# A change to a kernel

A Trainium2 kernel in Tile for eight cores. Each change is traced through the code before it is run; then its result is given, and at the end why.

## The inputs

From the reference program:

~~~python
kernel_name = 'mk_adaln_d1_jaxref_r8_506a92'
~~~

The reference program's inputs, by name, type and shape, before any split over the cores:

~~~text
L0_attn_x: bfloat16 [4, 512, 128]
L0_attn_wq: bfloat16 [128, 1024]
L0_attn_wk: bfloat16 [128, 256]
L0_attn_wv: bfloat16 [128, 256]
L0_attn_wr: bfloat16 [128, 64]
L0_attn_wo: bfloat16 [1024, 128]
L0_ffn_w_router: bfloat16 [128, 8]
L0_ffn_w_up: bfloat16 [7, 128, 512]
L0_ffn_w_gate: bfloat16 [7, 128, 512]
L0_ffn_w_down: bfloat16 [7, 512, 128]
L0_ffn_ws_up: bfloat16 [128, 512]
L0_ffn_ws_gate: bfloat16 [128, 512]
L0_ffn_ws_down: bfloat16 [512, 128]
L0_c: bfloat16 [4, 128]
L0_wmod: bfloat16 [128, 768]
~~~

## The kernel

This version passes the check below. Parts that the changes do not touch are left out, as marked.

~~~python
import math
from contextlib import ExitStack
import numpy as np
import concourse.bass as bass
from concourse import mybir
from concourse.kernels import custom_comms
DT = mybir.dt
F32, F16, BF16, F32R = DT.float32, DT.float16, DT.bfloat16, DT.float32r
ACT = mybir.ActivationFunctionType
ALU = mybir.AluOpType
AX = mybir.AxisListType
MAGIC = 12582912.0
# ... lines 13 to 25 left out
def kernel(tc, ins, outs):
# ... lines 27 to 50 left out
    with ExitStack() as es:
        cst = es.enter_context(tc.sbuf_pool(name="cst", bufs=1))
        dram = es.enter_context(tc.tile_pool(name="dram", bufs=1, space=bass.MemoryType.DRAM))
        at = es.enter_context(ExitStack())
        psW = at.enter_context(tc.psum_pool(name="psW", bufs=1))
        psS = at.enter_context(tc.psum_pool(name="psS", bufs=3))
        psR = at.enter_context(tc.psum_pool(name="psR", bufs=1))
        psO = at.enter_context(tc.psum_pool(name="psO", bufs=2))
# ... lines 59 to 62 left out
        def ps(pool, tag, shape=(128, 512), dt=F32):
            return pool.tile(list(shape), dt, name=tag, tag=tag)
        xb = cst.tile([128, 4, 128], BF16, name="xb")
        nc.sync.dma_start(out=xb[:], in_=x_in[0].rearrange("(t p) e -> p t e", p=128))
        cc = cst.tile([128, 1], BF16, name="cc")
        nc.scalar.dma_start(out=cc[:], in_=ins["L0_c"][:, :].rearrange("o e -> e o"))
        wmod = cst.tile([128, 768], BF16, name="wmod")
        nc.scalar.dma_start(out=wmod[:], in_=ins["L0_wmod"][:, :])
        k32 = cst.tile([128, 224], F32, name="k32")
# ... lines 72 to 76 left out
        wqs = cst.tile([128, 512], BF16, name="wqs")
        nc.sync.dma_start(out=wqs[:], in_=ins["L0_attn_wq"][:, :])
        wks = cst.tile([128, 128], BF16, name="wks")
        nc.sync.dma_start(out=wks[:], in_=ins["L0_attn_wk"][:, :])
        wvs = cst.tile([128, 128], BF16, name="wvs")
        nc.sync.dma_start(out=wvs[:], in_=ins["L0_attn_wv"][:, :])
        wos = cst.tile([128, 8, 128], BF16, name="wos")
# ... lines 84 to 101 left out
        def load_wd():
            for e in range(8):
                src = ins["L0_ffn_w_down"][e] if e < 7 else ins["L0_ffn_ws_down"][:, :]
                nc.sync.dma_start(out=wd[:, e], in_=src.rearrange("(c p) e -> p c e", p=128))
        id32 = k32[:, 0:128]
        theta = k32[:, 128:129]
        kma = k32[:, 129:130]
        kmb = k32[:, 130:131]
        halfpi = k32[:, 131:132]
        epsc = k32[:, 132:133]
        magc = k32[:, 133:134]
        id16 = k16[:, 0:128]
        neg16 = k16[:, 384:512]
        throw = k32[:, 136:168]
        tri16 = k16[:, 128:256]
        one16 = k16[:, 256:384]
        modc = cst.tile([128, 6], F32, name="modc")
        opc = cst.tile([128, 6], F32, name="opc")
# ... lines 120 to 122 left out
        def layernorm(wk1, src, nt, tag):
            st = wk1.tile([128, nt, 6], F32, name=tag + "st")
            mv = wk1.tile([128, nt, 2], F32, name=tag + "mv")
            sd = wk1.tile([128, nt], F32, name=tag + "sd")
            rs = wk1.tile([128, nt], F32, name=tag + "rs")
            nm = wk1.tile([128, nt], F32, name=tag + "nm")
            xn = wk1.tile([128, nt, 128], F32, name=tag + "xn")
            for t in range(nt):
                nc.vector.bn_stats(out=st[:, t, :], in_=src[:, t, :])
            for t in range(nt):
                nc.vector.bn_aggr(out=mv[:, t, :], in_=st[:, t, :])
            nc.scalar.activation(out=sd[:], in_=mv[:, :, 1], func=ACT.Sqrt, bias=epsc)
            nc.vector.reciprocal(out=rs[:], in_=sd[:])
            nc.vector.scalar_tensor_tensor(
                out=nm[:], in0=mv[:, :, 0], scalar=-1.0, in1=rs[:], op0=ALU.mult, op1=ALU.mult
            )
            for t in range(nt):
                nc.vector.tensor_scalar(
                    out=xn[:, t, :], in0=src[:, t, :], scalar1=rs[:, t : t + 1],
                    scalar2=nm[:, t : t + 1], op0=ALU.mult, op1=ALU.add,
                )
            return xn
        def transpose_mod(wk1, pt, xn, nt, ica, isa, tag, wkh=None, eng_l=nc.vector):
            for t in range(nt):
                nc.tensor.transpose(pt[:, t * 128 : (t + 1) * 128], xn[:, t, :], id32)
            n = nt * 128
            h32 = wk1.tile([128, n], F32, name=tag + "h32")
            hh = (wkh or wk1).tile([128, n], F16, name=tag + "hh")
            hl = (wkh or wk1).tile([128, n], F16, name=tag + "hl")
            nc.vector.tensor_scalar(
                out=h32[:], in0=pt[:, 0:n], scalar1=opc[:, ica : ica + 1], scalar2=modc[:, isa : isa + 1],
                op0=ALU.mult, op1=ALU.add,
            )
            nc.scalar.copy(out=hh[:], in_=h32[:])
            eng_l.tensor_tensor(out=hl[:], in0=h32[:], in1=hh[:], op=ALU.subtract)
            return h32, hh, hl
        if True:
            wkA = at.enter_context(tc.sbuf_pool(name="wkA", bufs=1))
            rq = at.enter_context(tc.sbuf_pool(name="rq", bufs=1))
            pre = ExitStack()
            wk1 = pre.enter_context(tc.sbuf_pool(name="wk1", bufs=1))
            rp = wk1
            qktt = []
            for i in range(2):
# ... lines 167 to 327 stand in the diff
                nc.scalar.activation(out=C, in_=w, func=ACT.Abs)
                nc.scalar.activation(out=C, in_=C, func=ACT.Sin, scale=-TWO_PI, bias=halfpi)
            def rope_tiles():
                return rq.tile([128, 2, 2, 512], F32R, name="stg", bufs=1)
            def rope_proj(p, dst, c0, n):
                for lh in range(2):
                    for i, hx in enumerate((hh, hl)):
                        nc.tensor.matmul(
                            out=dst[:, lh, 0:n], lhsT=wqd[:, p, lh].rearrange("p a b f -> p (a b f)"),
                            rhs=hx[:, c0 : c0 + n], start=(i == 0), stop=(i == 1),
                        )
            def rope_q(p, stg, pq, c0, n):
                C, S = cs[:, p, 0, c0 : c0 + n], cs[:, p, 1, c0 : c0 + n]
                ta = rq.tile([128, 2, n], F32, name=f"ta{n}", bufs=1)
                tb = rq.tile([128, 2, n], F32, name=f"tb{n}", bufs=1)
                q = stg[:, 0, :, c0 : c0 + n]
                for lh in range(2):
                    nc.vector.tensor_tensor(out=tb[:, lh, :], in0=pq[:, 1 - lh, 0:n], in1=S, op=ALU.mult)
                if n == 512:
                    for lh in range(2):
                        nc.vector.tensor_tensor(out=ta[:, lh, :], in0=pq[:, lh, 0:n], in1=C, op=ALU.mult)
                else:
                    nc.vector.tensor_tensor(
                        out=ta[:], in0=pq[:, :, 0:n], in1=C.unsqueeze(1).to_broadcast([128, 2, n]), op=ALU.mult
                    )
                nc.vector.tensor_tensor(out=q[:, 0, :], in0=ta[:, 0, :], in1=tb[:, 0, :], op=ALU.subtract)
                nc.vector.tensor_tensor(out=q[:, 1, :], in0=ta[:, 1, :], in1=tb[:, 1, :], op=ALU.add)
            tk = [rq.tile([128, 512], F32, name=f"tk{i}", bufs=1) for i in range(4)]
            def kparts(p):
                kv = p // 2
                return kk[:, kv, 0, :], kk[:, kv, 1, :], cs[:, p, 0, :], cs[:, p, 1, :]
            def rope_k_pool(p, stg, i):
                klo, khi, C, S = kparts(p)
                if i == 0:
                    nc.gpsimd.tensor_tensor(out=tk[0][:], in0=khi, in1=S, op=ALU.mult)
                elif i == 1:
                    nc.gpsimd.tensor_tensor(out=tk[1][:], in0=klo, in1=S, op=ALU.mult)
                elif i == 2:
                    nc.gpsimd.tensor_tensor(out=tk[2][:], in0=khi, in1=C, op=ALU.mult)
                else:
                    nc.gpsimd.tensor_tensor(out=stg[:, 1, 1, :], in0=tk[1][:], in1=tk[2][:], op=ALU.add)
            def rope_k_dve(p, stg):
                klo, khi, C, S = kparts(p)
                nc.vector.tensor_tensor(out=tk[3][:], in0=klo, in1=C, op=ALU.mult)
                nc.vector.tensor_tensor(out=stg[:, 1, 0, :], in0=tk[3][:], in1=tk[0][:], op=ALU.subtract)
            def rope_mask(p, eng=nc.sync, dst=None):
                eng.dma_start(
                    out=qktt[p % 2 if dst is None else dst][64:69].bitcast(F32),
                    in_=mk_d[20 * p : 20 * p + 20].rearrange("(r c) a n -> c a r n", c=5),
                )
            def rope_dma(p, stg, rs, eng=nc.sync, dst=None):
                qkt = qktt[p % 2 if dst is None else dst]
                for r in rs:
                    for lh in range(2):
                        eng.dma_start(
# ... lines 383 to 467 stand in the diff
            for ci, ch in enumerate(CHUNKS):
                o = QB[ci]
                for t_, jb in ch:
                    base[t_, jb] = o
                    o += 512 - 128 * jb
            PVORDER = [(0, 0), (0, 1), (0, 3), (1, 0), (1, 1), (1, 3), (0, 2), (1, 2)]
            Ps, Ys = {}, {}
            acc = wkA.tile([128, 4, 128], F32, name="acc")
            def view(P, o0, step, cnt):
                v = P[:].rearrange("p (a b) -> p a b", b=128)
                i0, k = o0 // 128, step // 128
                return v[:, i0 : i0 + k * (cnt - 1) + 1 : k, :]
# ... lines 480 to 485 left out
            def qk(u, ci):
                p, r = divmod(u, 4)
                s = r % 2
                if ci == 0:
                    Ps[u] = rp.tile([128, 2560], F32R, name="P", bufs=3)
                P = Ps[u]
                qt = qktt[p % 2]
                sp = ps(psS, "sc")
# ... lines 494 to 508 left out
            def pvm(u, lo, hi):
                p, r = divmod(u, 4)
                s, kv = r % 2, p // 2
                if lo == 0:
                    pos_[u] = ps(psO, "po")
                po, P = pos_[u], Ps[u]
# ... lines 515 to 522 left out
            def evac(u):
                p, r = divmod(u, 4)
                h, s = 2 * p + r // 2, r % 2
                po = pos_.pop(u)
# ... lines 527 to 537 left out
            def wo_mm(u, ts):
                p, r = divmod(u, 4)
                h, s = 2 * p + r // 2, r % 2
                if u not in pw_:
                    pw_[u] = psW.tile([128, 2, 512], F32, name="pw", tag="pw")
                kd = 65 if s == 0 else 128
                for t in ts:
                    nc.tensor.matmul(
                        out=pw_[u][:, t // 2, (t % 2) * 130 : (t % 2) * 130 + 130],
                        lhsT=Ys[u][0:kd, t * 128 : (t + 1) * 128], rhs=wor[s][0:kd, h, :], start=True, stop=True,
                    )
            def combine(u):
                p, r = divmod(u, 4)
                h, s = 2 * p + r // 2, r % 2
                pw = pw_.pop(u)
                Ys.pop(u)
                cf = rp.tile([128, 2, 2], F32, name="cf", bufs=2)
                den = pw[:, :, 0:260].rearrange("p a (b c) -> p a b c", c=130)[:, :, :, 128]
                nc.vector.reciprocal(out=cf[:], in_=den)
                nc.vector.tensor_tensor(
                    out=cf[:], in0=cf[:], in1=ww[:, h, s, :].rearrange("p (a b) -> p a b", b=2), op=ALU.mult
                )
                for t in range(4):
                    src = pw[:, t // 2, (t % 2) * 130 : (t % 2) * 130 + 128]
                    sc_ = cf[:, t // 2, t % 2 : t % 2 + 1]
                    if u == 0:
                        nc.vector.tensor_scalar(out=acc[:, t, :], in0=src, scalar1=sc_, scalar2=None, op0=ALU.mult)
                    else:
# ... lines 566 to 585 stand in the diff
                ngb = rp.tile([128, 128], BF16, name="ngb", bufs=1)
                nc.vector.tensor_copy(out=idb_[:], in_=id16)
                nc.vector.tensor_scalar(out=ngb[:], in0=tri16, scalar1=-1e30, scalar2=None, op0=ALU.mult)
                for p in range(4):
                    st_ = rope_tiles()
                    for i in range(4):
                        rope_k_pool(p, st_, i)
                    for k in range(2):
                        pq = psR.tile([128, 2, 256], F32, name="pr", tag="pr")
                        rope_proj(p, pq, 256 * k, 256)
                        rope_q(p, st_, pq, 256 * k, 256)
                    rope_k_dve(p, st_)
                    rope_mask(p, nc.gpsimd, 1)
                    rope_dma(p, st_, range(4), nc.gpsimd, 1)
                    for r in range(4):
                        s_ = r % 2
                        for qt in range(4):
                            n = 128 * (qt + 1)
                            sx = psW.tile([128, 2, 512], F32, name="pw", tag="pw")
                            for t_ in range(2):
                                nc.tensor.matmul(
                                    out=sx[:, t_, 0:n], lhsT=qktt[1][:, 0, r, n - 128 : n],
                                    rhs=qktt[1][:, 1, r - s_ + t_, 0:n], start=True, stop=False, skip_group_check=True,
                                )
                                nc.tensor.matmul(
                                    out=sx[:, t_, n - 128 : n], lhsT=idb_[:], rhs=ngb[:], start=False, stop=True,
                                    skip_group_check=True,
                                )
                            nc.vector.tensor_reduce(
                                out=mx[:, 16 * qt + 4 * p + r : 16 * qt + 4 * p + r + 1], in_=sx[:, :, 0:n],
                                op=ALU.max, axis=AX.XY,
                            )
                nc.vector.tensor_scalar(out=mx[:], in0=mx[:], scalar1=-1.0, scalar2=None, op0=ALU.mult)
                pt = psR.tile([128, 2, 256], F32, name="pr", tag="pr")
                nc.tensor.matmul(out=pt[0:64, 0, 0:128], lhsT=mx[:], rhs=id32, start=True, stop=True)
                mt = rp.tile([64, 128], F32, name="mt", bufs=1)
                nc.vector.tensor_copy(out=mt[:], in_=pt[0:64, 0, 0:128])
                rows = mk_d[:].rearrange("(u c) a n -> u c a n", c=5)
                for qt in range(4):
                    nc.gpsimd.dma_start(
                        out=rows[:, 4, 0, 128 * qt : 128 * qt + 128], in_=mt[16 * qt : 16 * qt + 16, :]
                    )
            unsafe = nc.values_load(
                flag[0:1, 0:1],
# ... lines 630 to 646 stand in the diff
                    if live and k < 2:
                        pq = psR.tile([128, 2, 256], F32, name="pr", tag="pr")
                        rope_proj(np_, pq, 256 * k, 256)
                        if k == 0:
                            stg = rope_tiles()
                            rope_mask(np_)
                        rope_q(np_, stg, pq, 256 * k, 256)
                    if live and k == 2:
                        rope_k_dve(np_, stg)
                    for ci in range(5):
                        if u < 16:
# ... lines 658 to 666 left out
                    if live and k < 3:
                        rope_k_pool(np_, stg, k + 1)
                    if live and k == 2:
                        rope_dma(np_, stg, range(4))
                    if k == 3 and np_ < 3:
                        rope_k_pool(np_ + 1, None, 0)
                    if u == 6:
                        pg = ps(psR, "pr")
# ... lines 675 to 697 left out
                    if u == 10:
                        part = rq.tile([128, 8, 256], F32, name="part", tag="part")
# ... lines 700 to 704 left out
            with tc.collective(replica_groups=[list(range(8))], shared_outs=[recv[:]], sems=1) as cx:
                (rsem,) = cx.sems
                inc = cx.remote_dma_broadcast_einops(recv[:], part[:], remote_sem=rsem, rearrange="R p S f -> S p R f")
# ... lines 708 to 714 left out
        wk1 = es.enter_context(tc.sbuf_pool(name="wk2", bufs=1))
# ... lines 716 to 734 left out
        pr = ps(psF, "f")
# ... lines 736 to 758 left out
        def gate_up(srcs, tag):
            acts = []
            for c2 in range(2):
# ... lines 762 to 772 left out
                pa = wk1.tile([128, 512], BF16, name=f"pa{tag}{c2}")
# ... lines 774 to 776 left out
        with tc.manual_schedule(engines={mybir.EngineType.Activation}):
# ... lines 778 to 839 left out
~~~

## The check

Each version is built for the chip and then run in the instruction-level simulator with its race detector on. The run must end, and the outputs must be finite and agree with the reference within bounds. A version can fail by a data race, a semaphore race, a deadlock, NaN or inf, wrong values, a read of memory that it has not written, or a refusal by the build. The simulator fills memory that was never written with NaN and refuses most reads of bytes that still belong to an earlier tile. Tile gives a tile its slot at its first write; tiles of one tag take their slots in the order in which the code first writes them, while other ready work may be reordered; a deadlock over slots is found when the kernel is built.

## Change 1, to the kernel above

~~~diff
--- before.py
+++ after.py
@@ -167,161 +167,90 @@
                 qkt_ = wkA.tile([128, 2, 4, 512], F32R, name=f"qkt{i}")
                 nc.gpsimd.memset(qkt_[64:128].bitcast(F32), 0.0)
                 qktt.append(qkt_)
-            ec = wk1.tile([128, 1], F32, name="ec")
-            nc.scalar.activation(out=ec[:], in_=cc[:], func=ACT.Exp, scale=-1.0)
-            xn = layernorm(wk1, xb, 4, "l1")
-            nc.vector.tensor_scalar(out=ec[:], in0=ec[:], scalar1=1.0, scalar2=None, op0=ALU.add)
-            rc = wk1.tile([128, 1], F32, name="rc")
-            nc.vector.reciprocal(out=rc[:], in_=ec[:])
-            sc = wk1.tile([128, 1], F32, name="sc")
-            nc.vector.tensor_tensor(out=sc[:], in0=rc[:], in1=cc[:], op=ALU.mult)
-            sc2 = wkA.tile([128, 2], F16, name="sc2")
-            nc.vector.tensor_copy(out=sc2[:, 0:1], in_=sc[:])
-            nc.vector.tensor_tensor(out=sc2[:, 1:2], in0=sc[:], in1=sc2[:, 0:1], op=ALU.subtract)
-            pm = ps(psO, "po")
-            for j in range(6):
-                nc.tensor.matmul(
-                    out=pm[:, 2 * j : 2 * j + 2], lhsT=wmod[:, j * 128 : (j + 1) * 128], rhs=sc2[:],
-                    start=True, stop=True,
-                )
-            mod2 = wk1.tile([128, 6, 2], F32, name="mod2")
-            nc.vector.tensor_copy(out=mod2[:], in_=pm[:, 0:12].rearrange("p (a b) -> p a b", b=2))
-            nc.vector.tensor_tensor(out=modc[:], in0=mod2[:, :, 0], in1=mod2[:, :, 1], op=ALU.add)
-            nc.vector.tensor_scalar(out=opc[:], in0=modc[:], scalar1=1.0, scalar2=None, op0=ALU.add)
-            h32, hh, hl = transpose_mod(wk1, ps(psO, "po"), xn, 4, 1, 0, "a", wkA)
-            pl = ps(psR, "pr")
+            wor = [wkA.tile([128, 8, 130], F32R, name=f"wor{s}") for s in range(2)]
+            for s in range(2):
+                lo, dr = (64, 64) if s == 0 else (0, 0)
+                nc.vector.memset(wor[s][lo : lo + 64].bitcast(F32), 0.0)
+                nc.vector.memset(wor[s][:, :, 128:130].bitcast(F32), 0.0)
+                nc.vector.memset(wor[s][dr : dr + 1, :, 128:129].bitcast(F32), 1.0)
+            qmt = wk1.tile([128, 4, 8, 2, 5], F16, name="qmt")
+            nc.gpsimd.memset(qmt[:], 0.0)
             wrs32 = wk1.tile([128, 32], F32, name="wrs32")
             nc.gpsimd.tensor_copy(out=wrs32[:], in_=wrs[:])
-            for t in range(4):
-                nc.tensor.matmul(
-                    out=pl[:, t * 32 : (t + 1) * 32], lhsT=h32[:, t * 128 : (t + 1) * 128], rhs=wrs32[:],
-                    start=True, stop=True,
-                )
-            lg = wk1.tile([128, 4, 8, 4], F32, name="lg")
-            nc.vector.tensor_copy(out=lg[:].rearrange("p t h n -> p (t h n)"), in_=pl[:, 0:128])
-            m1 = wk1.tile([128, 4, 8], F32, name="m1")
-            m2 = wk1.tile([128, 4, 8], F32, name="m2")
-            qmt = wk1.tile([128, 4, 8, 2, 5], F16, name="qmt")
-            nc.gpsimd.memset(qmt[:], 0.0)
-            nc.vector.tensor_reduce(out=m1[:], in_=lg[:], op=ALU.max, axis=AX.X)
-            nc.vector.tensor_tensor(
-                out=qmt[:, :, :, 0, 0:4], in0=lg[:], in1=m1[:].unsqueeze(3).to_broadcast([128, 4, 8, 4]),
-                op=ALU.is_equal,
-            )
-            lg2 = wk1.tile([128, 4, 8, 4], F32, name="lg2")
-            nc.vector.scalar_tensor_tensor(
-                out=lg2[:], in0=qmt[:, :, :, 0, 0:4], scalar=-1e30, in1=lg[:], op0=ALU.mult, op1=ALU.add
-            )
-            nc.vector.tensor_reduce(out=m2[:], in_=lg2[:], op=ALU.max, axis=AX.X)
-            nc.vector.tensor_tensor(
-                out=qmt[:, :, :, 1, 0:4], in0=lg2[:], in1=m2[:].unsqueeze(3).to_broadcast([128, 4, 8, 4]),
-                op=ALU.is_equal,
-            )
-            mem = wk1.tile([128, 4, 8, 4], F16, name="mem")
-            nc.vector.tensor_tensor(out=mem[:], in0=qmt[:, :, :, 0, 0:4], in1=qmt[:, :, :, 1, 0:4], op=ALU.add)
-            pc = ps(psR, "pr")
-            for t in range(4):
-                for u in range(t + 1):
-                    nc.tensor.matmul(
-                        out=pc[:, t * 32 : (t + 1) * 32], lhsT=(tri16 if u == t else one16),
-                        rhs=mem[:, u].rearrange("p h n -> p (h n)"), start=(u == 0), stop=(u == t),
-                    )
-            ppt = wk1.tile([128, 4, 8, 2], F16, name="ppt")
-            sm = wk1.tile([128, 32, 2, 4], F32, name="sm")
-            nc.vector.tensor_tensor(
-                out=sm[:], in0=qmt[:].rearrange("p t h s c -> p (t h) s c")[:, :, :, 0:4],
-                in1=pc[:, 0:128].rearrange("p (a n) -> p a n", n=4).unsqueeze(2).to_broadcast([128, 32, 2, 4]),
-                op=ALU.mult,
-            )
-            with nc.allow_low_precision("integer counts up to 511 are exact in float16"):
-                nc.vector.tensor_reduce(
-                    out=ppt[:].rearrange("p t h s -> p (t h) s"), in_=sm[:], op=ALU.add, axis=AX.X
-                )
             wkd = wk1.tile([128, 2, 2, 4, 32], BF16, name="wkd")
             nc.gpsimd.tensor_copy(
                 out=wkd[:].rearrange("p a b r f -> p (a b) r f"),
                 in_=wks[:].rearrange("p (a f) -> p a f", f=32).unsqueeze(2).to_broadcast([128, 4, 4, 32]),
             )
             wqd = wkA.tile([128, 4, 2, 2, 2, 32], BF16, name="wqd")
-            def dup_wq(p):
+            for p in range(4):
                 for lh in range(2):
                     nc.gpsimd.tensor_copy(
                         out=wqd[:, p, lh],
                         in_=wqs[:].rearrange("p (h l f) -> p h l f", l=2, f=32)[:, 2 * p : 2 * p + 2, lh, :]
                         .unsqueeze(2).to_broadcast([128, 2, 2, 32]),
                     )
-            dup_wq(0)
+            osel = wk1.tile([128, 5, 10], BF16, name="osel")
+            nc.gpsimd.tensor_copy(out=osel[:].rearrange("p a b -> p (a b)"), in_=k32[:, 168:218])
+            vv = [wkA.tile([128, 4, 2, 128], F32R, name=f"vv{s}") for s in range(2)]
+            vone = wk1.tile([128, 8, 64], F32, name="vone")
+            nc.gpsimd.memset(vone[:], 0.0)
+            nc.gpsimd.memset(vone[:, :, 0:1], 1.0)
+            for s in range(2):
+                nc.gpsimd.tensor_copy(
+                    out=vv[s][:].rearrange("p t k c -> p (t k) c")[:, :, 64 - 64 * s : 128 - 64 * s], in_=vone[:]
+                )
+            for s in range(2):
+                nc.gpsimd.tensor_copy(
+                    out=wor[s][64 * s : 64 * s + 64, :, 0:128], in_=wos[64 * s : 64 * s + 64]
+                )
+            kk = wkA.tile([128, 2, 2, 512], F32, name="kk")
+            cs = wkA.tile([128, 4, 2, 512], F32, name="cs")
+            qkm = wk1.tile([80, 2, 512], F32, name="qkm")
+            mk_d = dram.tile([80, 2, 512], F32, name="mk_d")
+            sqt = wk1.tile([128, 5, 512], BF16, name="sqt")
+            flag = wkA.tile([1, 1], DT.int32, name="flag")
             ppb = wk1.tile([128, 4, 4, 32], F16, name="ppb")
             ppf = [wk1.tile([128, 4, 4, 32], F32, name=f"ppf{p}") for p in range(1, 4)]
+            ppt = wk1.tile([128, 4, 8, 2], F16, name="ppt")
+            scb = wkA.tile([128, 2, 128], F16, name="scb")
+            wdif = wkA.tile([128, 4, 8], F32, name="wdif")
+            ww = wkA.tile([128, 8, 2, 4], F32, name="ww")
+            wsum = wkA.tile([128, 4, 8], F32, name="wsum")
+            late = wkA.tile([128, 1], F32, name="late")
+            def kproj(kv, lh):
+                pk = ps(psO, "po")
+                for i, hx in enumerate((hh, hl)):
+                    nc.tensor.matmul(
+                        out=pk[:], lhsT=wkd[:, kv, lh].rearrange("p r f -> p (r f)"), rhs=hx[:],
+                        start=(i == 0), stop=(i == 1),
+                    )
+                nc.scalar.copy(out=kk[:, kv, lh, :], in_=pk[:])
+            def norm_sq(j):
+                pn = ps(psS, "sc")
+                wsrc = wqs[:, 128 * j : 128 * j + 128] if j < 4 else wks[:]
+                nc.tensor.matmul(out=pn[:], lhsT=wsrc, rhs=hh[:], start=True, stop=True)
+                nc.scalar.activation(out=sqt[:, j, :], in_=pn[:], func=ACT.Square)
             def pos_of(p):
                 src = ppt[:].rearrange("p t h s -> p t (h s)")[:, :, 4 * p : 4 * p + 4]
                 return src.unsqueeze(3).to_broadcast([128, 4, 4, 32])
-            nc.vector.tensor_copy(out=ppb[:], in_=pos_of(0))
-            for p in range(1, 4):
-                nc.gpsimd.tensor_tensor(
-                    out=ppf[p - 1][:], in0=pos_of(p),
-                    in1=throw.unsqueeze(1).unsqueeze(1).to_broadcast([128, 4, 4, 32]), op=ALU.mult,
-                )
-            for p in range(1, 4):
-                dup_wq(p)
-            pmk = ps(psO, "po")
-            for t in range(4):
+            def angle_mm(p):
+                pa = ps(psS, "sc")
+                for t in range(4):
+                    nc.tensor.matmul(
+                        out=pa[:, t * 128 : (t + 1) * 128],
+                        lhsT=(ppb if p == 0 else ppf[p - 1])[:, t].rearrange("p a f -> p (a f)"),
+                        rhs=(id16 if p == 0 else id32), start=(t == 0), stop=True, skip_group_check=True,
+                    )
+                return pa
+            def angle_red(pa):
+                a2 = wk1.tile([128, 512], F16, name="a2", bufs=2)
+                nc.vector.tensor_scalar(
+                    out=a2[:], in0=pa[:], scalar1=MAGIC, scalar2=MAGIC, op0=ALU.add, op1=ALU.subtract
+                )
                 nc.tensor.matmul(
-                    out=pmk[0:80, t * 128 : (t + 1) * 128],
-                    lhsT=qmt[:, t].rearrange("p h s c -> p (h s c)"), rhs=id16, start=True, stop=True,
-                )
-            qkm = wk1.tile([80, 2, 512], F32, name="qkm")
-            mk_d = dram.tile([80, 2, 512], F32, name="mk_d")
-            def mask_rows():
-                nc.scalar.copy(out=qkm[:, 0, :], in_=pmk[0:80, :])
-                nc.scalar.activation(
-                    out=qkm[:, 1, :], in_=pmk[0:80, :], func=ACT.Identity, scale=kma[0:80], bias=kmb[0:80]
-                )
-                nc.sync.dma_start(out=mk_d[:], in_=qkm[:])
-            kk = wkA.tile([128, 2, 2, 512], F32, name="kk")
-            def project_k(kv):
-                for lh in range(2):
-                    pk = ps(psO, "po")
-                    for i, hx in enumerate((hh, hl)):
-                        nc.tensor.matmul(
-                            out=pk[:], lhsT=wkd[:, kv, lh].rearrange("p r f -> p (r f)"), rhs=hx[:],
-                            start=(i == 0), stop=(i == 1),
-                        )
-                    nc.scalar.copy(out=kk[:, kv, lh, :], in_=pk[:])
-            cs = wkA.tile([128, 4, 2, 512], F32, name="cs")
-            def angles(p):
-                pa = ps(psS, "sc")
-                if p == 0:
-                    for t in range(4):
-                        nc.tensor.matmul(
-                            out=pa[:, t * 128 : (t + 1) * 128],
-                            lhsT=ppb[:, t].rearrange("p a f -> p (a f)"), rhs=id16, start=True, stop=True,
-                        )
-                    a1 = wk1.tile([128, 512], F32, name="a1")
-                    w = wk1.tile([128, 512], F32, name="w0")[:]
-                    nc.vector.tensor_scalar(
-                        out=a1[:], in0=pa[:], scalar1=theta, scalar2=MAGIC, op0=ALU.mult, op1=ALU.add
-                    )
-                    nc.vector.tensor_scalar(out=a1[:], in0=a1[:], scalar1=MAGIC, scalar2=None, op0=ALU.subtract)
-                    nc.vector.scalar_tensor_tensor(
-                        out=w, in0=pa[:], scalar=theta, in1=a1[:], op0=ALU.mult, op1=ALU.subtract
-                    )
-                else:
-                    for t in range(4):
-                        nc.tensor.matmul(
-                            out=pa[:, t * 128 : (t + 1) * 128],
-                            lhsT=ppf[p - 1][:, t].rearrange("p a f -> p (a f)"), rhs=id32,
-                            start=(t == 0), stop=True, skip_group_check=True,
-                        )
-                    a2 = wk1.tile([128, 512], F16, name="a2", bufs=2)
-                    nc.vector.tensor_scalar(
-                        out=a2[:], in0=pa[:], scalar1=MAGIC, scalar2=MAGIC, op0=ALU.add, op1=ALU.subtract
-                    )
-                    nc.tensor.matmul(
-                        out=pa[:], lhsT=neg16, rhs=a2[:], start=False, stop=True, skip_group_check=True
-                    )
-                    w = pa[:]
-                return w
+                    out=pa[:], lhsT=neg16, rhs=a2[:], start=False, stop=True, skip_group_check=True
+                )
             def sincos(p, w):
                 C, S = cs[:, p, 0, :], cs[:, p, 1, :]
                 nc.scalar.activation(out=S, in_=w, func=ACT.Sin, scale=TWO_PI)
@@ -383,85 +312,197 @@
                             out=qkt[32 * lh : 32 * lh + 32, :, r, :].bitcast(F32),
                             in_=stg[32 * r : 32 * r + 32, :, lh, :].bitcast(F32),
                         )
-            osel = wk1.tile([128, 5, 10], BF16, name="osel")
-            nc.gpsimd.tensor_copy(out=osel[:].rearrange("p a b -> p (a b)"), in_=k32[:, 168:218])
-            sqt = wk1.tile([128, 5, 512], BF16, name="sqt")
-            nrm = psW.tile([128, 2, 512], F32, name="pw", tag="pw")
-            def norms(j):
-                pn = ps(psS, "sc")
-                wsrc = wqs[:, 128 * j : 128 * j + 128] if j < 4 else wks[:]
-                nc.tensor.matmul(out=pn[:], lhsT=wsrc, rhs=hh[:], start=True, stop=True)
-                nc.scalar.activation(out=sqt[:, j, :], in_=pn[:], func=ACT.Square)
-                nc.tensor.matmul(
-                    out=nrm[0:10, 0, :], lhsT=osel[:, j, :], rhs=sqt[:, j, :], start=(j == 0), stop=(j == 4)
-                )
-            flag = wkA.tile([1, 1], DT.int32, name="flag")
-            def norm_flag():
+            with tc.manual_schedule(
+                engines={mybir.EngineType.PE, mybir.EngineType.Activation, mybir.EngineType.DVE}
+            ):
+                ec = wk1.tile([128, 1], F32, name="ec")
+                rc = wk1.tile([128, 1], F32, name="rc")
+                sc = wk1.tile([128, 1], F32, name="sc")
+                sc2 = wkA.tile([128, 2], F16, name="sc2")
+                st = wk1.tile([128, 4, 6], F32, name="st")
+                mv = wk1.tile([128, 4, 2], F32, name="mv")
+                sd = wk1.tile([128, 4], F32, name="sd")
+                rs = wk1.tile([128, 4], F32, name="rs")
+                nm = wk1.tile([128, 4], F32, name="nm")
+                xn = wk1.tile([128, 4, 128], F32, name="xn")
+                h32 = wk1.tile([128, 512], F32, name="h32")
+                hh = wkA.tile([128, 512], F16, name="hh")
+                hl = wkA.tile([128, 512], F16, name="hl")
+                nc.scalar.activation(out=ec[:], in_=cc[:], func=ACT.Exp, scale=-1.0)
+                for t in range(4):
+                    nc.vector.bn_stats(out=st[:, t, :], in_=xb[:, t, :])
+                for t in range(4):
+                    nc.vector.bn_aggr(out=mv[:, t, :], in_=st[:, t, :])
+                nc.scalar.activation(out=sd[:], in_=mv[:, :, 1], func=ACT.Sqrt, bias=epsc)
+                nc.vector.tensor_scalar(out=ec[:], in0=ec[:], scalar1=1.0, scalar2=None, op0=ALU.add)
+                nc.vector.reciprocal(out=rc[:], in_=ec[:])
+                nc.vector.tensor_tensor(out=sc[:], in0=rc[:], in1=cc[:], op=ALU.mult)
+                nc.vector.tensor_copy(out=sc2[:, 0:1], in_=sc[:])
+                nc.vector.tensor_tensor(out=sc2[:, 1:2], in0=sc[:], in1=sc2[:, 0:1], op=ALU.subtract)
+                pm = ps(psO, "po")
+                for j in range(6):
+                    nc.tensor.matmul(
+                        out=pm[:, 2 * j : 2 * j + 2], lhsT=wmod[:, j * 128 : (j + 1) * 128], rhs=sc2[:],
+                        start=True, stop=True,
+                    )
+                nc.vector.reciprocal(out=rs[:], in_=sd[:])
+                nc.vector.scalar_tensor_tensor(
+                    out=nm[:], in0=mv[:, :, 0], scalar=-1.0, in1=rs[:], op0=ALU.mult, op1=ALU.mult
+                )
+                pt = ps(psO, "po")
+                for t in range(4):
+                    if t % 2 == 0:
+                        nc.vector.tensor_scalar(
+                            out=xn[:, t, :], in0=xb[:, t, :], scalar1=rs[:, t : t + 1],
+                            scalar2=nm[:, t : t + 1], op0=ALU.mult, op1=ALU.add,
+                        )
+                    else:
+                        nc.scalar.activation(
+                            out=xn[:, t, :], in_=xb[:, t, :], func=ACT.Identity, scale=rs[:, t : t + 1],
+                            bias=nm[:, t : t + 1],
+                        )
+                    nc.tensor.transpose(pt[:, t * 128 : (t + 1) * 128], xn[:, t, :], id32)
+                mod2 = wk1.tile([128, 6, 2], F32, name="mod2")
+                nc.vector.tensor_copy(out=mod2[:], in_=pm[:, 0:12].rearrange("p (a b) -> p a b", b=2))
+                nc.vector.tensor_tensor(out=modc[:], in0=mod2[:, :, 0], in1=mod2[:, :, 1], op=ALU.add)
+                nc.vector.tensor_scalar(out=opc[:], in0=modc[:], scalar1=1.0, scalar2=None, op0=ALU.add)
+                nc.vector.tensor_scalar(
+                    out=h32[:], in0=pt[:], scalar1=opc[:, 1:2], scalar2=modc[:, 0:1], op0=ALU.mult, op1=ALU.add
+                )
+                pl = ps(psR, "pr")
+                for t in range(4):
+                    nc.tensor.matmul(
+                        out=pl[:, t * 32 : (t + 1) * 32], lhsT=h32[:, t * 128 : (t + 1) * 128], rhs=wrs32[:],
+                        start=True, stop=True,
+                    )
+                nc.scalar.copy(out=hh[:], in_=h32[:])
+                nc.vector.tensor_tensor(out=hl[:], in0=h32[:], in1=hh[:], op=ALU.subtract)
+                for j in range(3):
+                    norm_sq(j)
+                kproj(0, 0)
+                lg = wk1.tile([128, 4, 8, 4], F32, name="lg")
+                lg2 = wk1.tile([128, 4, 8, 4], F32, name="lg2")
+                m1 = wk1.tile([128, 4, 8], F32, name="m1")
+                m2 = wk1.tile([128, 4, 8], F32, name="m2")
+                mem = wk1.tile([128, 4, 8, 4], F16, name="mem")
+                nc.vector.tensor_copy(out=lg[:].rearrange("p t h n -> p (t h n)"), in_=pl[:, 0:128])
+                nc.vector.tensor_reduce(out=m1[:], in_=lg[:], op=ALU.max, axis=AX.X)
+                nc.vector.tensor_tensor(
+                    out=qmt[:, :, :, 0, 0:4], in0=lg[:], in1=m1[:].unsqueeze(3).to_broadcast([128, 4, 8, 4]),
+                    op=ALU.is_equal,
+                )
+                nc.vector.scalar_tensor_tensor(
+                    out=lg2[:], in0=qmt[:, :, :, 0, 0:4], scalar=-1e30, in1=lg[:], op0=ALU.mult, op1=ALU.add
+                )
+                nc.vector.tensor_reduce(out=m2[:], in_=lg2[:], op=ALU.max, axis=AX.X)
+                nc.vector.tensor_tensor(
+                    out=qmt[:, :, :, 1, 0:4], in0=lg2[:], in1=m2[:].unsqueeze(3).to_broadcast([128, 4, 8, 4]),
+                    op=ALU.is_equal,
+                )
+                nc.vector.tensor_tensor(
+                    out=mem[:], in0=qmt[:, :, :, 0, 0:4], in1=qmt[:, :, :, 1, 0:4], op=ALU.add
+                )
+                nc.vector.tensor_tensor(out=wdif[:], in0=m2[:], in1=m1[:], op=ALU.subtract)
+                pc = ps(psR, "pr")
+                for t in range(4):
+                    for u in range(t + 1):
+                        nc.tensor.matmul(
+                            out=pc[:, t * 32 : (t + 1) * 32], lhsT=(tri16 if u == t else one16),
+                            rhs=mem[:, u].rearrange("p h n -> p (h n)"), start=(u == 0), stop=(u == t),
+                        )
+                pmk = ps(psO, "po")
+                for t in range(4):
+                    nc.tensor.matmul(
+                        out=pmk[0:80, t * 128 : (t + 1) * 128],
+                        lhsT=qmt[:, t].rearrange("p h s c -> p (h s c)"), rhs=id16, start=True, stop=True,
+                    )
+                nc.scalar.copy(out=qkm[:, 0, :], in_=pmk[0:80, :])
+                nc.scalar.activation(
+                    out=qkm[:, 1, :], in_=pmk[0:80, :], func=ACT.Identity, scale=kma[0:80], bias=kmb[0:80]
+                )
+                nc.sync.dma_start(out=mk_d[:], in_=qkm[:])
+                kproj(0, 1)
+                for j in range(3, 5):
+                    norm_sq(j)
+                sm = wk1.tile([128, 32, 2, 4], F32, name="sm")
+                nc.vector.tensor_tensor(
+                    out=sm[:], in0=qmt[:].rearrange("p t h s c -> p (t h) s c")[:, :, :, 0:4],
+                    in1=pc[:, 0:128].rearrange("p (a n) -> p a n", n=4).unsqueeze(2).to_broadcast([128, 32, 2, 4]),
+                    op=ALU.mult,
+                )
+                with nc.allow_low_precision("integer counts up to 511 are exact in float16"):
+                    nc.vector.tensor_reduce(
+                        out=ppt[:].rearrange("p t h s -> p (t h) s"), in_=sm[:], op=ALU.add, axis=AX.X
+                    )
+                nc.vector.tensor_copy(out=ppb[:], in_=pos_of(0))
+                for p in range(1, 4):
+                    nc.gpsimd.tensor_tensor(
+                        out=ppf[p - 1][:], in0=pos_of(p),
+                        in1=throw.unsqueeze(1).unsqueeze(1).to_broadcast([128, 4, 4, 32]), op=ALU.mult,
+                    )
+                junk = wk1.tile([128, 1], F32, name="junk")
+                nc.scalar.activation(out=junk[:], in_=ppt[:, 0, 0, 0:1], func=ACT.Sin, scale=0.001)
+                pa0 = angle_mm(0)
+                a1 = wk1.tile([128, 512], F32, name="a1")
+                w0 = wk1.tile([128, 512], F32, name="w0")
+                nc.vector.tensor_scalar(
+                    out=a1[:], in0=pa0[:], scalar1=theta, scalar2=MAGIC, op0=ALU.mult, op1=ALU.add
+                )
+                nc.vector.tensor_scalar(out=a1[:], in0=a1[:], scalar1=MAGIC, scalar2=None, op0=ALU.subtract)
+                nc.vector.scalar_tensor_tensor(
+                    out=w0[:], in0=pa0[:], scalar=theta, in1=a1[:], op0=ALU.mult, op1=ALU.subtract
+                )
+                pq0 = psW.tile([128, 2, 512], F32, name="pw", tag="pw")
+                rope_proj(0, pq0, 0, 512)
+                stg0 = rope_tiles()
+                pa1 = angle_mm(1)
+                sincos(0, w0[:])
+                angle_red(pa1)
+                nrm = ps(psR, "pr")
+                for j in range(5):
+                    nc.tensor.matmul(
+                        out=nrm[0:10, :], lhsT=osel[:, j, :], rhs=sqt[:, j, :], start=(j == 0), stop=(j == 4)
+                    )
+                for i in range(4):
+                    rope_k_pool(0, stg0, i)
+                rope_q(0, stg0, pq0, 0, 512)
+                pa2 = angle_mm(2)
+                sincos(1, pa1[:])
                 mxn = wk1.tile([10, 1], F32, name="mxn")
                 okn = wk1.tile([10, 1], F16, name="okn")
-                nc.vector.tensor_reduce(out=mxn[:], in_=nrm[0:10, 0, :], op=ALU.max, axis=AX.X)
+                nc.vector.tensor_reduce(out=mxn[:], in_=nrm[0:10, :], op=ALU.max, axis=AX.X)
                 nc.vector.tensor_scalar(out=okn[:], in0=mxn[:], scalar1=NORM2_SAFE, scalar2=None, op0=ALU.is_le)
                 pf = ps(psO, "po")
                 nc.tensor.matmul(out=pf[0:1, 0:1], lhsT=okn[:], rhs=one16[0:10, 0:1], start=True, stop=True)
+                angle_red(pa2)
                 nc.vector.tensor_scalar(out=flag[:], in0=pf[0:1, 0:1], scalar1=9.5, scalar2=None, op0=ALU.is_lt)
-            junk = wk1.tile([128, 1], F32, name="junk")
-            w0 = angles(0)
-            with tc.manual_schedule(engines={mybir.EngineType.Activation}):
-                project_k(0)
-                for j in range(2):
-                    norms(j)
-                mask_rows()
-                for j in range(2, 5):
-                    norms(j)
-                norm_flag()
-                pq0 = psW.tile([128, 2, 512], F32, name="pw", tag="pw")
-                nc.scalar.activation(out=junk[:], in_=ppt[:, 0, 0, 0:1], func=ACT.Sin, scale=0.001)
-                rope_proj(0, pq0, 0, 512)
-                stg0 = rope_tiles()
-                sincos(0, w0)
-                for i in range(4):
-                    rope_k_pool(0, stg0, i)
-                rope_q(0, stg0, pq0, 0, 512)
                 rope_k_dve(0, stg0)
-                rope_dma(0, stg0, range(4))
-                load_wd()
-                project_k(1)
-                for p in range(1, 4):
-                    sincos(p, angles(p))
-            vv = [wkA.tile([128, 4, 2, 128], F32R, name=f"vv{s}") for s in range(2)]
-            vone = wk1.tile([128, 8, 64], F32, name="vone")
-            nc.gpsimd.memset(vone[:], 0.0)
-            nc.gpsimd.memset(vone[:, :, 0:1], 1.0)
-            for s in range(2):
-                nc.gpsimd.tensor_copy(
-                    out=vv[s][:].rearrange("p t k c -> p (t k) c")[:, :, 64 - 64 * s : 128 - 64 * s], in_=vone[:]
-                )
-            pv = ps(psO, "po")
-            scb = wkA.tile([128, 2, 128], F16, name="scb")
-            for i in range(2):
-                nc.vector.tensor_scalar(
-                    out=scb[:, i, :], in0=one16, scalar1=sc2[:, i : i + 1], scalar2=None, op0=ALU.mult
-                )
-            for t in range(4):
-                for i, hx in enumerate((hh, hl)):
-                    nc.tensor.matmul(
-                        out=pv[:, t * 128 : (t + 1) * 128], lhsT=hx[:, t * 128 : (t + 1) * 128], rhs=wvs[:],
-                        start=(i == 0), stop=(i == 1),
-                    )
-            for s in range(2):
-                nc.scalar.copy(
-                    out=vv[s][:].rearrange("p t k c -> p (t k) c")[:, :, 64 * s : 64 * s + 64],
-                    in_=pv[:].rearrange("p (a d) -> p a d", d=64),
-                )
-            wdif = wkA.tile([128, 4, 8], F32, name="wdif")
-            nc.vector.tensor_tensor(out=wdif[:], in0=m2[:], in1=m1[:], op=ALU.subtract)
-            late = wkA.tile([128, 1], F32, name="late")
-            nc.vector.tensor_scalar(out=late[:], in0=cs[:, 3, 0, 0:1], scalar1=0.0, scalar2=None, op0=ALU.mult)
+                sincos(2, pa2[:])
+                pa3 = angle_mm(3)
+                angle_red(pa3)
+                sincos(3, pa3[:])
+                pv = ps(psO, "po")
+                for t in range(4):
+                    for i, hx in enumerate((hh, hl)):
+                        nc.tensor.matmul(
+                            out=pv[:, t * 128 : (t + 1) * 128], lhsT=hx[:, t * 128 : (t + 1) * 128], rhs=wvs[:],
+                            start=(i == 0), stop=(i == 1),
+                        )
+                for s in range(2):
+                    nc.scalar.copy(
+                        out=vv[s][:].rearrange("p t k c -> p (t k) c")[:, :, 64 * s : 64 * s + 64],
+                        in_=pv[:].rearrange("p (a d) -> p a d", d=64),
+                    )
+                nc.scalar.activation(out=wdif[:], in_=wdif[:], func=ACT.Exp)
+                kproj(1, 0)
+                kproj(1, 1)
+                for i in range(2):
+                    nc.vector.tensor_scalar(
+                        out=scb[:, i, :], in0=one16, scalar1=sc2[:, i : i + 1], scalar2=None, op0=ALU.mult
+                    )
+            load_wd()
             pre.close()
             rp = at.enter_context(tc.sbuf_pool(name="rp", bufs=2))
-            wor = [wkA.tile([128, 8, 130], F32R, name=f"wor{s}") for s in range(2)]
-            ww = wkA.tile([128, 8, 2, 4], F32, name="ww")
-            wsum = wkA.tile([128, 4, 8], F32, name="wsum")
             QB = [0, 512, 1024, 1536, 2048]
             CHUNKS = (((0, 0),), ((0, 1), (0, 3)), ((1, 0),), ((1, 1), (1, 3)), ((0, 2), (1, 2)))
             base = {}
@@ -566,20 +607,6 @@
                         nc.vector.scalar_tensor_tensor(
                             out=acc[:, t, :], in0=src, scalar=sc_, in1=acc[:, t, :], op0=ALU.mult, op1=ALU.add
                         )
-            for s in range(2):
-                lo, dr = (64, 64) if s == 0 else (0, 0)
-                nc.vector.memset(wor[s][lo : lo + 64].bitcast(F32), 0.0)
-                nc.vector.memset(wor[s][:, :, 128:130].bitcast(F32), 0.0)
-                nc.vector.memset(wor[s][dr : dr + 1, :, 128:129].bitcast(F32), 1.0)
-                nc.gpsimd.tensor_copy(
-                    out=wor[s][64 * s : 64 * s + 64, :, 0:128], in_=wos[64 * s : 64 * s + 64]
-                )
-            nc.scalar.activation(out=wdif[:], in_=wdif[:], func=ACT.Exp, bias=late[:])
-            nc.vector.tensor_scalar(out=wsum[:], in0=wdif[:], scalar1=1.0, scalar2=None, op0=ALU.add)
-            nc.vector.reciprocal(out=ww[:, :, 0, :], in_=wsum[:].rearrange("p t h -> p h t"))
-            nc.vector.tensor_tensor(
-                out=ww[:, :, 1, :], in0=wdif[:].rearrange("p t h -> p h t"), in1=ww[:, :, 0, :], op=ALU.mult
-            )
             def true_max():
                 mx = rp.tile([128, 64], F32, name="mx", bufs=1)
                 idb_ = rp.tile([128, 128], BF16, name="idbx", bufs=1)
@@ -630,17 +657,24 @@
                 engines=[mybir.EngineType.PE, mybir.EngineType.DVE, mybir.EngineType.Pool],
                 min_val=0, max_val=1,
             )
-            with tc.If(unsafe > 0):
+            with tc.If(unsafe > 0, preferred_fallthrough_block=False):
                 true_max()
             stg = stg0
-            rope_mask(0)
             with tc.manual_schedule(
                 engines={
                     mybir.EngineType.PE, mybir.EngineType.Activation, mybir.EngineType.SP,
                     mybir.EngineType.DVE, mybir.EngineType.Pool,
                 }
             ):
+                rope_dma(0, stg0, (0,))
+                rope_mask(0)
+                rope_dma(0, stg0, (1, 2, 3))
                 rope_k_pool(1, None, 0)
+                nc.vector.tensor_scalar(out=wsum[:], in0=wdif[:], scalar1=1.0, scalar2=None, op0=ALU.add)
+                nc.vector.reciprocal(out=ww[:, :, 0, :], in_=wsum[:].rearrange("p t h -> p h t"))
+                nc.vector.tensor_tensor(
+                    out=ww[:, :, 1, :], in0=wdif[:].rearrange("p t h -> p h t"), in1=ww[:, :, 0, :], op=ALU.mult
+                )
                 for u in range(18):
                     np_, k = u // 4 + 1, u % 4
                     live = np_ < 4 and u < 16
~~~

### Trace

1. Hunks in order.
- Hunk 1 hoists the `wor` memsets and copies, `qmt`, `wqd`, `osel`, `vv`, and tile declarations. It splits out `kproj`, `norm_sq`, `angle_mm` and `angle_red`.
- Hunk 2 writes the whole prologue inside `tc.manual_schedule` for PE, Activation and DVE. It moves `nrm` from psW to psR, drops the write of `late`, and drops the prologue's `rope_dma(0, stg0, range(4))`.
- Hunk 3 removes the old `wor`/`ww` code.
- Hunk 4 adds `preferred_fallthrough_block=False` to the If. After the If, inside a schedule that also covers SP and Pool, it issues `rope_dma(0, stg0, (0,))`, `rope_mask(0)`, `rope_dma(0, stg0, (1, 2, 3))`, and then `wsum`/`ww`.

2. Do the hoisted names resolve, and are their bytes written before they are read? `kproj`, `norm_sq` and `rope_proj` use `hh`/`hl`, which are bound at the top of the manual block before any of them is called. `wor[0]` gets zeros in rows 64..127, zeros in columns 128:130, 1.0 at row 64, and Pool's copy into rows 0..63. `wor[1]` is the mirror image. These are the same writes as before, only earlier. `late` loses its printed writer, and its one printed reader (`bias=late[:]`) goes with it; left-out lines cannot be judged.

3. Can psO "po" with two slots stall the new order? The first writes run pm, pt, pk00, pmk, pk01, pf, pv, pk10, pk11.
- First: pk00 needs pm released. Its reader is the `mod2` copy, which DVE runs before `h32`, and `h32` precedes `hh`.
- Middle: pf needs pmk released by the two ACT reads into `qkm`, which come well ahead in ACT order.
- Last: pk11 needs pv released. ACT copies pv into `vv` before the `kk` copies, and PE needs nothing later.
No cycle arises here.

4. psS "sc" with three slots: norm 0, 1, 2, then 3, 4, then pa0..pa3. Norm 3 waits for the Square of norm 0. pa0 waits for norm 2, pa1 for norm 3, pa2 for norm 4, and all these Squares precede `junk` on ACT. pa3 waits for pa0, whose readers are the DVE `a1` and `w0` instructions. Those precede the `a2` work, so this order also advances.

5. psR with one slot: pl is released by the `lg` copy, pc by `sm`, and nrm by `mxn`. On DVE, `rope_q` stands before `mxn` and needs `sincos(0)` and pq0; neither needs nrm released. pq0 is [128,2,512] F32, two banks, and each `rope_proj` output is 512 fp32, which is one bank. The Trainium skill's PSUM page limits one matmul output to one bank, so this is legal. Banks: 2 + 3 + 1 + 2 = 8.

6. Accumulation flags in `angle_mm`: t = 0 has start=True and t = 1..3 have start=False on disjoint columns of the same bank. The skill's PSUM page says a first_mm clears the bits of the whole bank, so the later columns find clear bits and overwrite. The neg16 matmul then adds where the bits are set. For p = 0 the flags now differ from the old start=True each time, with the same sums. Values hold.

7. `wdif`: DVE writes m2 - m1, ACT applies Exp in place, and after the If DVE reads it for `wsum`. The writes and reads are tracked on one tile. Its consumer `ww` is written before the loop reaches `combine`. Closed by program order under tracking.

8. The moved `rope_dma` is the remaining place. Where does stg0 live? `rope_tiles` returns `rq.tile([128, 2, 2, 512], F32R, name="stg", bufs=1)`: one slot for the tag. In the old code all four r of `rope_dma(0, stg0, range(4))` stood before the If, so stg0's last reader preceded it. Now the reads of stg0 stand after it.

9. Who else takes that slot in between? `true_max`, inside `tc.If(unsafe > 0, ...)`, runs `st_ = rope_tiles()` for p = 0, 1, 2, 3. For p = 0, the first write of `st_` (`rope_k_pool(0, st_, 3)` or `rope_q`) needs the only "stg" slot. stg0 took it in the prologue and keeps it until its last accessor finishes, and that accessor is `rope_dma(0, stg0, (1, 2, 3))`.

10. Could those DMAs be scheduled ahead of the If, since they go out on SP and the If's loaded engines are PE, DVE and Pool? For `rope_dma(0, stg0, (0,))` taken alone, perhaps: it reads stg0 and writes `qktt[0]`, while `true_max` uses `qktt[1]`. The next SP instruction is `rope_mask(0)`, which reads `mk_d[0:20]`. `true_max` ends with gpsimd DMAs into `rows[:, 4, 0, ...]`, where `rows` is `mk_d` regrouped by c=5. Rows 4, 9, 14 and 19 lie inside 0:20. So `rope_mask(0)` must follow the If.

11. The second block names `mybir.EngineType.SP`, so SP keeps code order: `rope_dma` (0,), then `rope_mask(0)`, then `rope_dma` (1, 2, 3). The chain is therefore:
- `st_`'s first write inside the If waits for stg0's release;
- the release waits for `rope_dma(0, stg0, (1, 2, 3))`;
- that waits in SP order for `rope_mask(0)`;
- that waits for `true_max`'s write of `mk_d`, inside the If and after `st_`.
The cycle closes. It also closes under the simpler reading, in which nothing after the If goes ahead of it.

12. Does it matter that the branch may not be taken at run time? The If body is traced and scheduled as a unit in either case, and its slot requests must be met when the kernel is built. The flag's value does not enter.

13. Remaining places, briefly. `tk` tiles are single persistent tiles, so re-use in `true_max` is ordinary write-after-read tracking. `preferred_fallthrough_block` is an argument whose acceptance no printed line shows. SBUF growth is small, since the moved tiles already belonged to wkA, so no sum is formed.

14. Weighing: the prologue's PSUM rotations advance and its values hold. The single "stg" slot is claimed by `true_max` while stg0 still has readers after the If, and `rope_mask(0)` pins those readers behind it. This holds on every schedule and is met at build time, ahead of any simulated step. The forecast is a slot deadlock found by the build.

Verdict before the run: it deadlocks (chance of passing: 6 in 100).

### Result

The version deadlocked.

~~~text
concourse.bass_interp.DeadlockException: Deadlock detected!
Tile stg_478 (needed by I-472, BassTileConditionalBlock from kernel.py::660) is waiting for a slot of tag 'stg' (without tag= or offset=, a tile's tag is its name) of pool 'rq' (bufs=1); all of that tag's slots are held by stg_360.
If the tiles on a line above must be live at the same time, raise bufs= for their tag or give some of them another tag.
Core 0, ins I-1035, InstDMACopy from kernel.py::303 deadlocked waiting for instruction I-1030, InstDMACopy from kernel.py::652 to complete in instruction I-1035
Core 0, ins I-1035, InstDMACopy from kernel.py::303 deadlocked waiting for instruction I-1027, InstDMACopy from kernel.py::652 to complete in instruction I-1035
Core 0, ins I-1036, InstDMACopy from kernel.py::311 deadlocked waiting for instruction I-1035, InstDMACopy from kernel.py::303 to start in instruction I-1036
Core 0, ins I-1037, InstDMACopy from kernel.py::311 deadlocked waiting for instruction I-1036, InstDMACopy from kernel.py::311 to start in instruction I-1037
Core 0, ins I-1038, InstDMACopy from kernel.py::311 deadlocked waiting for instruction I-1037, InstDMACopy from kernel.py::311 to start in instruction I-1038
Core 0, ins I-1041, InstDMACopy from kernel.py::311 deadlocked waiting for instruction I-1040, InstDMACopy from /opt
~~~

## Trying a fix

Steps 8 to 11 hold: stg_478 is st_ in true_max, stg_360 is stg0. I-1035 is rope_mask(0), held by I-1030 and I-1027, the writes into mk_d; I-1036 to I-1038 are rope_dma pieces queued behind it. The last line is cut. stg0's reads must precede the If.

~~~diff
--- before.py
+++ after.py
@@ -501,4 +501,5 @@
                         out=scb[:, i, :], in0=one16, scalar1=sc2[:, i : i + 1], scalar2=None, op0=ALU.mult
                     )
+            rope_dma(0, stg0, range(4))
             load_wd()
             pre.close()
@@ -667,7 +668,5 @@
                 }
             ):
-                rope_dma(0, stg0, (0,))
                 rope_mask(0)
-                rope_dma(0, stg0, (1, 2, 3))
                 rope_k_pool(1, None, 0)
                 nc.vector.tensor_scalar(out=wsum[:], in0=wdif[:], scalar1=1.0, scalar2=None, op0=ALU.add)
~~~

All readers of stg0 now stand before the If and need only the prologue's rope results, so the single slot is released before st_ is written. rope_mask(0) stays after the writes of mk_d and touches rows 64:69 of qktt[0], apart from rows 0:64 that rope_dma writes. No tile or space is added. The remaining risk is a second fault in the rewritten prologue or in left-out lines that the build's stop hid. Chance of passing: 84 in 100.

The patched version passed the check.

The pass confirms that the cycle is gone and that no second fault behind it fails the check on the paths that the run took; the patched version was not run on a chip. The patch cures the fault and gives up the order around `rope_mask(0)`, with r = 0 first. In the try's cause, "stg0's reads must precede the If" is too strong: a slot apart from `stg0`'s for `st_` in `true_max` would also break the cycle, though its space was not summed.

## Why change 1 failed

The rule that decides is that a tile keeps its slot until its last accessor has finished, and `rope_tiles` gives the tag "stg" one slot. The code's `bufs=1` shows the one slot, and the message shows `stg_360` holding it while the If waits for it. The earlier kernel had the same `rope_tiles` and `true_max`, but it ran `rope_dma(0, stg0, range(4))` before the If, so nothing that read `stg0` waited for what the If writes.

On a chip. The build stops while the instructions are being ordered, so no program exists and nothing reaches a chip.

The trace in hindsight. The forecast was right, and by the right cause. Steps 8 to 11 decided it. On recount, one reason is too broad: step 13 says that the moved tiles already belonged to wkA, but `qmt`, `osel`, `qkm` and `sqt` are wk1 tiles before and after; the forecast does not rest on this. The slot rotations, the 2 + 3 + 1 + 2 = 8 banks and the mask rows all agree with the code.

Step 11's "simpler reading", that nothing passes the If, was a guess that the chain did not need. Step 13 left `preferred_fallthrough_block` and the space sum open, and step 2 left unseen readers of `late`. The patched version keeps all of these and passes, so none of them fails the check, and neither do the PSUM rotations. The trace named no second fault, and the run showed none.

To carry over. When reads of a tile in a bufs=1 tag are moved past an If, look for another tile of that tag written inside the If, and for data the moved reads, or instructions ordered before them, must take from it.
